# A change to a kernel

A Trainium2 kernel in raw Bass. Each change is traced through the code before it is run; then its result is given, and at the end why.

## The kernel

This version passes the check below.

~~~python
from contextlib import ExitStack
import concourse.bass as bass
from concourse import mybir
F32 = mybir.dt.float32
F32R = mybir.dt.float32r
I32 = mybir.dt.int32
ALU = mybir.AluOpType
ACT = mybir.ActivationFunctionType
P = 128
SLOTS = 27
PAD = 32
SPG = P // PAD
GROUPS = P // SPG
BATCH = 4
BANK = 512
GPB = 4
UNIT = 2 * GPB
SPAN = SLOTS // 2 + 1
PAIRS = SLOTS * (SLOTS - 1) // 2
PAIR_TILES = [(a, min(a + P, PAIRS)) for a in range(0, PAIRS, P)]
EARLY = 5
LATE = 3
LATE_FROM = 2
LATE_AT = ((0, 1), (0, 3), (1, 1))
LOOKUPS = EARLY + LATE
RING = 3
HOTS = 3
LOADED = 5
AHEAD = ((1, 1, 1, 1, 2), (1, 1, 1, 1, 1), (1, 1, 1, 1, 1))
WARM = 26
SPLIT_BEFORE = EARLY + 2
BEHIND = 1
GAP_CHUNKS = (4, 4)
def look_rows(vocabulary):
    return max(n for n in range(1, P + 1) if vocabulary % n == 0)
def pair_rows(dense_dim, order):
    def row(a, b):
        return dense_dim + a * (SLOTS - 1) - a * (a - 1) // 2 + b - a - 1
    feature = [0] + [f + 1 for f in order]
    rows = []
    for k in range(1, SPAN + 1):
        for c in range(SLOTS - 1):
            rows.append(row(*sorted(feature[s] for s in divmod(c * SLOTS + c + k, SLOTS))))
    return rows[:PAIRS]
def looked_slots(t):
    return EARLY if t < LATE_FROM else LOOKUPS
def dlrm_tower(nc, dense, ids, look_ids, tables, w_dense_a, w_pairs, w_dense_b, w2, columns, out):
    B, D = dense.shape
    L, T = LOOKUPS, len(tables)
    F = T - EARLY
    TILES = B // P
    N1, N2 = w2.shape
    C1, C2 = N1 // P, N2 // P
    LP = look_rows(tables[0].shape[0])
    LC = tables[0].shape[0] // LP
    BATCHES = [[range(a, min(a + BATCH, T)) for a in range(looked_slots(t), T, BATCH)] for t in range(TILES)]
    UNITS = GROUPS // UNIT
    assert D == P and T == SLOTS - 1
    def batches_before(t, j=0):
        return sum(len(b) for b in BATCHES[:t]) + j
    with ExitStack() as ctx:
        def sb(name, shape, dt=F32):
            return ctx.enter_context(nc.sbuf_tensor(name, shape, dt))
        def psum(name, shape):
            return ctx.enter_context(nc.psum_tensor(name, shape, F32))
        def sem(name):
            return ctx.enter_context(nc.semaphore(name))
        ids_sb = sb("ids_sb", [P, TILES, T], I32)
        look_ids_sb = sb("look_ids_sb", [P, L, B], I32)
        look_sb = sb("look_sb", [LP, LOADED, LC, D])
        row_of = sb("row_of", [LP, LC])
        look_hi = sb("look_hi", [LP, RING, LC, D], F32R)
        look_lo = sb("look_lo", [LP, RING, LC, D], F32R)
        minus_row = sb("minus_row", [LP, LC])
        distance = sb("distance", [LP, B])
        one_hot = sb("one_hot", [LP, HOTS, LC, B], F32R)
        dense_sb = sb("dense_sb", [P, TILES, D])
        early = sb("early", [P, 1 + L, B])
        rows = sb("rows", [P, 2, F, D])
        feats = sb("feats", [P, GROUPS, SPG, PAD])
        gram_sb = sb("gram_sb", [P, SLOTS, GROUPS])
        dots_pad = sb("dots_pad", [P, SLOTS + 1, PAD])
        dots = sb("dots", [P, (SLOTS + 1) * SLOTS])
        pairs = sb("pairs", [P, SPAN * (SLOTS - 1)])
        pairs_t = sb("pairs_t", [P, len(PAIR_TILES), P])
        h1 = sb("h1", [P, C1, P])
        h2 = sb("h2", [P, C2, P])
        y = sb("y", [1, B])
        ident = sb("ident", [P, P])
        wd_sb = sb("wd_sb", [P, 2, N1])
        wd_sum = sb("wd_sum", [P, N1])
        wp_sb = sb("wp_sb", [P, len(PAIR_TILES), N1])
        w2_sb = sb("w2_sb", [P, C1, N2])
        columns_sb = sb("columns_sb", [P, C1 + 2 * C2])
        b1_sb, b2_sb, w3_sb = (columns_sb[:, a:b] for a, b in ((0, C1), (C1, C1 + C2), (C1 + C2, C1 + 2 * C2)))
        turn_ps = psum("turn_ps", [P, 2, BATCH, P])
        gram_ps = psum("gram_ps", [P, 2 * UNIT // GPB, BANK])
        pair_ps = psum("pair_ps", [P, BANK])
        look_ps = psum("look_ps", [P, BANK])
        def h1_ps(c):
            return gram_ps[:, c, 0:P]
        def h2_ps(m):
            return (pair_ps if m == 0 else look_ps)[:, 0:P]
        assert C1 == 2 * UNIT // GPB and C2 == 2
        y_ps = pair_ps[0:1, P:2 * P]
        ids_loaded = sem("ids_loaded")
        look_ids_loaded = [sem(f"look_ids_loaded_{i}") for i in range(L)]
        dense_loaded = sem("dense_loaded")
        look_loaded = [sem(f"look_loaded_{i}") for i in range(L)]
        columns_loaded = sem("columns_loaded")
        dense_weights_loaded = sem("dense_weights_loaded")
        wd_summed = sem("wd_summed")
        weights_loaded = sem("weights_loaded")
        gathered = [sem(f"gathered_{f}") for f in range(F)]
        zeroed = sem("zeroed")
        ident_made = sem("ident_made")
        rows_numbered = sem("rows_numbered")
        rows_negated = sem("rows_negated")
        pads_zeroed = sem("pads_zeroed")
        dense_turned = sem("dense_turned")
        dense_kept = sem("dense_kept")
        early_placed = sem("early_placed")
        hot_made = sem("hot_made")
        distance_made = sem("distance_made")
        last_hot_made = sem("last_hot_made")
        hi_made = sem("hi_made")
        lo_made = sem("lo_made")
        looked = sem("looked")
        look_kept = sem("look_kept")
        turned = sem("turned")
        kept = sem("kept")
        gram_done = sem("gram_done")
        drawn_dve = sem("drawn_dve")
        drawn_act = sem("drawn_act")
        dots_turned = sem("dots_turned")
        dots_packed = sem("dots_packed")
        pairs_packed = sem("pairs_packed")
        pairs_turned = sem("pairs_turned")
        pairs_kept = sem("pairs_kept")
        l1_done = sem("l1_done")
        h1_kept = sem("h1_kept")
        l2_done = sem("l2_done")
        h2_kept = [sem(f"h2_kept_{m}") for m in range(C2)]
        l3_done = sem("l3_done")
        y_kept = sem("y_kept")
        y_stored = sem("y_stored")
        def turn_bank(t, j):
            return batches_before(t, j) % 2
        def keep_batch(copy, t, j):
            first, n = 1 + BATCHES[t][j][0], len(BATCHES[t][j])
            src = turn_ps[:, turn_bank(t, j), 0:n, :].rearrange("p f (s q) -> p s q f", s=SPG)
            return copy(feats[:, :, :, first:first + n].rearrange("p q s f -> p s q f"), src)
        def look_samples(i):
            return slice(0 if i < EARLY else LATE_FROM * P, B)
        def look_bank(i):
            samples = look_samples(i)
            bank = pair_ps if i < EARLY and i % 2 else look_ps
            return bank[:, 0:samples.stop - samples.start]
        def between(t, step):
            if t == TILES - 1:
                return [], []
            begin, n = sum(AHEAD[t][:step]), len(BATCHES[t + 1])
            end = begin + AHEAD[t][step] if step < len(AHEAD[t]) else n
            return [EARLY + e for e, at in enumerate(LATE_AT) if at == (t, step)], range(min(begin, n), min(end, n))
        def draw_block(copy, u, s):
            at = slice(s * PAD, (s + 1) * PAD)
            bank = (u % 2) * (UNIT // GPB)
            src = gram_ps[at, bank:bank + UNIT // GPB, 0:GPB * SPG * SLOTS].rearrange(
                "p h (l s c) -> p h l s c", l=GPB, s=SPG)[:, :, :, s, :]
            dst = gram_sb[at, :, u * UNIT:(u + 1) * UNIT].rearrange("p c (h l) -> p h l c", l=GPB)
            return copy(dst, src)
        def first_turned_after(i):
            n = len(BATCHES[0])
            skip = max(EARLY - n, BEHIND)
            return range(max(i - skip, 0), n if i == EARLY - 1 else max(i + 1 - skip, 0))
        block = ctx.enter_context(nc.Block())
        @block.sync
        def _(sp):
            sp.dma_start(ids_sb[:], ids.rearrange("(t p) f -> p t f", p=P)).then_inc(ids_loaded, 16)
            for i in range(L):
                sp.dma_start(look_ids_sb[:, i, :], look_ids[i].partition_broadcast(P)).then_inc(look_ids_loaded[i], 16)
                if i == SPLIT_BEFORE:
                    sp.wait_ge(gathered[F - 1], 16)
                if i >= LOADED:
                    sp.wait_ge(lo_made, i - LOADED + 1)
                sp.dma_start(look_sb[:, i % LOADED, :, :].rearrange("p k d -> p (k d)"),
                             tables[i].rearrange("(p k) d -> p (k d)", k=LC)).then_inc(look_loaded[i], 16)
                if i == 0:
                    sp.dma_start(dense_sb[:], dense.rearrange("(t p) d -> p t d", p=P)).then_inc(dense_loaded, 16)
                if i == EARLY - 1:
                    sp.dma_start(wd_sb[:, 0, :], w_dense_a).then_inc(dense_weights_loaded, 16)
                    sp.dma_start(wd_sb[:, 1, :], w_dense_b).then_inc(dense_weights_loaded, 16)
                    sp.dma_start(columns_sb[:], columns).then_inc(columns_loaded, 16)
            for i, (a, b) in enumerate(PAIR_TILES):
                sp.dma_start(wp_sb[0:b - a, i, :], w_pairs[a:b, :]).then_inc(weights_loaded, 16)
            sp.dma_start(w2_sb[:], w2.rearrange("(c p) n -> p c n", p=P)).then_inc(weights_loaded, 16)
            sp.wait_ge(y_kept, TILES)
            sp.dma_start(out.rearrange("b o -> o b"), y[:]).then_inc(y_stored, 16)
            sp.wait_ge(y_stored, 16)
        WEIGHTS = 16 * (1 + len(PAIR_TILES))
        @block.gpsimd
        def _(pool):
            nc.gpsimd.memset(ident[:], 0.0).then_inc(zeroed, 1)
            nc.gpsimd.iota(row_of[:], [[1, LC]], base=0, channel_multiplier=LC,
                           allow_small_or_imprecise_dtypes=True).then_inc(rows_numbered, 1)
            pool.wait_ge(zeroed, 1)
            nc.gpsimd.affine_select(out=ident[:], in_=ident[:], compare_op=ALU.not_equal, fill=1.0, base=0,
                                    pattern=[[-1, P]], channel_multiplier=1).then_inc(ident_made, 1)
            pool.wait_ge(ids_loaded, 16)
            for t in range(TILES):
                for j, which in enumerate(BATCHES[t]):
                    for f in which:
                        if t >= 1:
                            pool.wait_ge(gathered[f - EARLY], t * 16)
                        if t >= 2:
                            pool.wait_ge(turned, batches_before(t - 2, (f - looked_slots(t - 2)) // BATCH) + 1)
                        nc.gpsimd.indirect_dma_start(
                            out=rows[:, t % 2, f - EARLY, :], out_offset=None, in_=tables[f],
                            in_offset=bass.IndirectOffsetOnAxis(ap=ids_sb[:, t, f:f + 1], axis=0)
                        ).then_inc(gathered[f - EARLY], 16)
        @block.tensor
        def _(pe):
            def look_up(i):
                pe.wait_ge(hot_made, i + 1)
                if i < EARLY:
                    pe.wait_ge(last_hot_made, i + 1)
                pe.wait_ge(lo_made, i + 1)
                if i >= EARLY:
                    pe.wait_ge(look_kept, i)
                elif i >= 2:
                    pe.wait_ge(look_kept, i - 1)
                for k in range(LC):
                    for part in (look_hi, look_lo):
                        last = nc.tensor.matmul(look_bank(i), part[:, i % RING, k, :],
                                                one_hot[:, i % HOTS, k, look_samples(i)],
                                                start=(k == 0 and part is look_hi),
                                                stop=(k == LC - 1 and part is look_lo))
                last.then_inc(looked, 1)
            def turn(t, j):
                if batches_before(t, j) >= 2:
                    pe.wait_ge(kept, batches_before(t, j) - 1)
                for at, f in enumerate(BATCHES[t][j]):
                    pe.wait_ge(gathered[f - EARLY], (t + 1) * 16)
                    last = nc.tensor.transpose(turn_ps[:, turn_bank(t, j), at, :], rows[:, t % 2, f - EARLY, :],
                                               ident[:])
                last.then_inc(turned, 1)
            def gram(t):
                pe.wait_ge(kept, batches_before(t + 1))
                pe.wait_ge(early_placed, t + 1)
                for u in range(UNITS):
                    if u >= 2:
                        pe.wait_ge(drawn_dve, t * UNITS + u - 1)
                        pe.wait_ge(drawn_act, t * UNITS + u - 1)
                    for i in range(UNIT):
                        q = u * UNIT + i
                        at = i % GPB * SPG * SLOTS
                        dst = gram_ps[:, (u % 2) * (UNIT // GPB) + i // GPB, at:at + SPG * SLOTS]
                        last = nc.tensor.matmul(dst.rearrange("p (s c) -> p s c", s=SPG),
                                                feats[:, q, :, :].rearrange("p s c -> p (s c)"),
                                                feats[:, q, :, 0:SLOTS], start=True, stop=True)
                    last.then_inc(gram_done, 1)
            def layer1_dense(t, half):
                for c in range(half * C1 // 2, (half + 1) * C1 // 2):
                    drawn = t * UNITS + UNITS - 1 + c // (UNIT // GPB)
                    pe.wait_ge(drawn_dve, drawn)
                    pe.wait_ge(drawn_act, drawn)
                    nc.tensor.matmul(h1_ps(c), wd_sum[:, c * P:(c + 1) * P], early[:, 0, bass.ds(t * P, P)],
                                     start=True, stop=False)
            def turn_pairs(t):
                pe.wait_ge(pairs_packed, t + 1)
                for i, (a, b) in enumerate(PAIR_TILES):
                    last = nc.tensor.transpose(pair_ps[0:b - a, i * P:(i + 1) * P], pairs[:, a:b], ident[:])
                last.then_inc(pairs_turned, 1)
            def layer1_pairs(t):
                if t == 0:
                    pe.wait_ge(weights_loaded, WEIGHTS)
                for c in range(C1):
                    for i, (a, b) in enumerate(PAIR_TILES):
                        pe.wait_ge(pairs_kept, t * 2 + (1 if b - a == P else 2))
                        last = nc.tensor.matmul(h1_ps(c), wp_sb[0:b - a, i, c * P:(c + 1) * P],
                                                pairs_t[0:b - a, i, :], start=False,
                                                stop=(i == len(PAIR_TILES) - 1))
                    last.then_inc(l1_done, 1)
            def layer2(t):
                pe.wait_ge(look_kept, EARLY + sum(at <= (t, 3) for at in LATE_AT))
                for m in range(C2):
                    for c in range(C1):
                        if m == 0:
                            pe.wait_ge(h1_kept, t * C1 + c + 1)
                        last = nc.tensor.matmul(h2_ps(m), w2_sb[:, c, m * P:(m + 1) * P], h1[:, c, :],
                                                start=(c == 0), stop=(c == C1 - 1))
                    last.then_inc(l2_done, 1)
            def layer3(t):
                for m in range(C2):
                    pe.wait_ge(h2_kept[m], t + 1)
                    last = nc.tensor.matmul(y_ps, w3_sb[:, m:m + 1], h2[:, m, :], start=(m == 0), stop=(m == C2 - 1))
                last.then_inc(l3_done, 1)
            def ahead(t, step):
                late, batches = between(t, step)
                for i in late:
                    look_up(i)
                for j in batches:
                    turn(t + 1, j)
            pe.wait_ge(ident_made, 1)
            for _ in range(WARM):
                nc.tensor.transpose(pair_ps[:, 0:P], ident[:], ident[:])
            pe.wait_ge(dense_loaded, 16)
            for t in range(TILES):
                last = nc.tensor.transpose(turn_ps[:, 1, t, :], dense_sb[:, t, :], ident[:])
            last.then_inc(dense_turned, 1)
            for i in range(EARLY):
                look_up(i)
                if i == 0:
                    pe.wait_ge(dense_kept, 1)
                for j in first_turned_after(i):
                    turn(0, j)
            for t in range(TILES):
                gram(t)
                if t == 0:
                    pe.wait_ge(wd_summed, 1)
                layer1_dense(t, 0)
                ahead(t, 0)
                layer1_dense(t, 1)
                for step, do in enumerate((turn_pairs, layer1_pairs, layer2, layer3)):
                    ahead(t, 1 + step)
                    do(t)
                ahead(t, 5)
        @block.vector
        def _(dve):
            def make_hot(i, chunks=range(LC)):
                samples = look_samples(i)
                if chunks[0] == 0:
                    dve.wait_ge(look_ids_loaded[i], 16)
                    if i >= HOTS:
                        dve.wait_ge(looked, i - HOTS + 1)
                for k in chunks:
                    last = nc.vector.tensor_scalar(one_hot[:, i % HOTS, k, samples], look_ids_sb[0:LP, i, samples],
                                                   row_of[:, k:k + 1], None, ALU.is_equal)
                if chunks[-1] == (LC - 2 if i < EARLY else LC - 1):
                    last.then_inc(hot_made, 1)
            def make_lo(i):
                dve.wait_ge(hi_made, i + 1)
                nc.vector.tensor_tensor(look_lo[:, i % RING, :, :], look_sb[:, i % LOADED, :, :],
                                        look_hi[:, i % RING, :, :].bitcast(F32), ALU.subtract).then_inc(lo_made, 1)
            def tile(t):
                late = [i for i in range(SPLIT_BEFORE, L) if i == SPLIT_BEFORE + t]
                for u in range(UNITS):
                    dve.wait_ge(gram_done, t * UNITS + u + 1)
                    draw_block(nc.vector.tensor_copy, u, 0)
                    draw_block(nc.vector.tensor_copy, u, 1).then_inc(drawn_dve, 1)
                    for i in late:
                        if u < len(GAP_CHUNKS):
                            begin = sum(GAP_CHUNKS[:u])
                            make_hot(i, range(begin, begin + GAP_CHUNKS[u]))
                        elif u == len(GAP_CHUNKS):
                            make_lo(i)
                dve.wait_ge(drawn_dve, (t + 1) * UNITS)
                dve.wait_ge(drawn_act, (t + 1) * UNITS)
                nc.vector.transpose(dots_pad[:, 0:SLOTS, :].rearrange("p c f -> p (c f)"),
                                    gram_sb[:].rearrange("p c q -> p (c q)")).then_inc(dots_turned, 1)
                dve.wait_ge(dots_turned, t + 1)
                nc.vector.tensor_copy(dots[:].rearrange("p (c f) -> p c f", f=SLOTS),
                                      dots_pad[:, :, 0:SLOTS]).then_inc(dots_packed, 1)
                dve.wait_ge(dots_packed, t + 1)
                nc.vector.tensor_copy(pairs[:].rearrange("p (k c) -> p k c", k=SPAN),
                                      dots[:, 1:1 + (SLOTS - 1) * (SLOTS + 1)].rearrange(
                                          "p (c k) -> p k c", k=SLOTS + 1)[:, 0:SPAN, :]).then_inc(pairs_packed, 1)
                dve.wait_ge(pairs_turned, t + 1)
                whole = PAIRS // P
                nc.vector.tensor_copy(pairs_t[:, 0:whole, :],
                                      pair_ps[:, 0:whole * P].rearrange("p (i b) -> p i b", b=P)
                                      ).then_inc(pairs_kept, 1)
                rest = PAIRS - whole * P
                nc.vector.tensor_copy(pairs_t[0:rest, whole, :], pair_ps[0:rest, whole * P:(whole + 1) * P]
                                      ).then_inc(pairs_kept, 1)
                for c in range(C1):
                    dve.wait_ge(l1_done, t * C1 + c + 1)
                    nc.vector.tensor_scalar(h1[:, c, :], h1_ps(c), b1_sb[:, c:c + 1], 0.0,
                                            ALU.add, ALU.max).then_inc(h1_kept, 1)
                dve.wait_ge(l2_done, t * C2 + 1)
                nc.vector.tensor_scalar(h2[:, 0, :], h2_ps(0), b2_sb[:, 0:1], 0.0, ALU.add, ALU.max).then_inc(h2_kept[0], 1)
                dve.wait_ge(l3_done, t + 1)
                nc.vector.tensor_copy(y[:, bass.ds(t * P, P)], y_ps).then_inc(y_kept, 1)
            nc.vector.memset(feats[:, :, :, SLOTS:PAD], 0.0).then_inc(pads_zeroed, 1)
            nc.vector.memset(dots_pad[:, SLOTS, :], 0.0).then_inc(pads_zeroed, 1)
            dve.wait_ge(pads_zeroed, 2)
            dve.wait_ge(rows_numbered, 1)
            for i in range(SPLIT_BEFORE):
                make_hot(i, range(LC - 1 if i < EARLY else LC))
                make_lo(i)
            dve.wait_ge(dense_weights_loaded, 32)
            nc.vector.tensor_tensor(wd_sum[:], wd_sb[:, 0, :], wd_sb[:, 1, :], ALU.add).then_inc(wd_summed, 1)
            dve.wait_ge(columns_loaded, 16)
            for t in range(TILES):
                tile(t)
        @block.scalar
        def _(act):
            def make_hi(i):
                act.wait_ge(look_loaded[i], 16)
                if i >= RING:
                    act.wait_ge(looked, i - RING + 1)
                nc.scalar.copy(look_hi[:, i % RING, :, :], look_sb[:, i % LOADED, :, :]).then_inc(hi_made, 1)
            def make_last_hot(i):
                act.wait_ge(look_ids_loaded[i], 16)
                if i >= HOTS:
                    act.wait_ge(looked, i - HOTS + 1)
                if i >= 1:
                    act.wait_ge(last_hot_made, i)
                nc.scalar.activation(distance[:], look_ids_sb[0:LP, i, :], ACT.Abs,
                                     bias=minus_row[:, LC - 1:LC]).then_inc(distance_made, 1)
                act.wait_ge(distance_made, i + 1)
                nc.scalar.activation(one_hot[:, i % HOTS, LC - 1, :], distance[:], ACT.Relu,
                                     bias=1.0, scale=-1.0).then_inc(last_hot_made, 1)
            def keep_look(i):
                act.wait_ge(looked, i + 1)
                nc.scalar.copy(early[:, 1 + i, look_samples(i)], look_bank(i)).then_inc(look_kept, 1)
            def place_early(t):
                n = 1 + looked_slots(t)
                act.wait_ge(look_kept, looked_slots(t))
                nc.scalar.copy(feats[:, :, :, 0:n].rearrange("p q s f -> p s q f"),
                               early[:, 0:n, t * P:(t + 1) * P].rearrange("p f (s q) -> p s q f", s=SPG)
                               ).then_inc(early_placed, 1)
            def keep(t, j):
                act.wait_ge(turned, batches_before(t, j) + 1)
                keep_batch(nc.scalar.copy, t, j).then_inc(kept, 1)
            act.wait_ge(rows_numbered, 1)
            nc.scalar.activation(minus_row[:], row_of[:], ACT.Copy, scale=-1.0).then_inc(rows_negated, 1)
            act.wait_ge(rows_negated, 1)
            make_hi(0)
            make_last_hot(0)
            act.wait_ge(dense_turned, 1)
            nc.scalar.copy(early[:, 0, :].rearrange("p (t b) -> p t b", b=P), turn_ps[:, 1, :, :]).then_inc(dense_kept, 1)
            make_hi(1)
            make_last_hot(1)
            for i in range(EARLY):
                if i + 2 <= EARLY:
                    make_hi(i + 2)
                if i + 2 < EARLY:
                    make_last_hot(i + 2)
                keep_look(i)
                if i == EARLY - 1:
                    act.wait_ge(dense_kept, 1)
                    place_early(0)
                for j in first_turned_after(i):
                    keep(0, j)
            for i in range(EARLY + 1, SPLIT_BEFORE):
                make_hi(i)
            act.wait_ge(columns_loaded, 16)
            for t in range(TILES):
                for u in range(UNITS):
                    act.wait_ge(gram_done, t * UNITS + u + 1)
                    draw_block(nc.scalar.copy, u, 2)
                    draw_block(nc.scalar.copy, u, 3).then_inc(drawn_act, 1)
                    if u == 0 and SPLIT_BEFORE + t < L:
                        make_hi(SPLIT_BEFORE + t)
                for step in range(6):
                    if step == 4:
                        act.wait_ge(l2_done, (t + 1) * C2)
                        nc.scalar.activation(h2[:, 1, :], h2_ps(1), ACT.Relu, bias=b2_sb[:, 1:2]).then_inc(h2_kept[1], 1)
                    late, batches = between(t, step)
                    for i in late:
                        keep_look(i)
                    for j in batches:
                        keep(t + 1, j)
                    if step == 1 and t + 1 < TILES:
                        place_early(t + 1)
TABLES = SLOTS - 1
def kernel(**inputs):
    import numpy as np
    import concourse.bacc as bacc
    from concourse.bass_utils import run_bass_kernel_spmd
    w1 = np.asarray(inputs["W_top1"])
    dense = np.asarray(inputs["r_dense_features"])
    ids = np.asarray(inputs["ids"])
    B, D = dense.shape
    sizes = [inputs[f"tbl_{i}"].shape[0] for i in range(TABLES)]
    looked = [i for i in range(TABLES) if sizes[i] == min(sizes)][:LOOKUPS]
    order = looked + [i for i in range(TABLES) if i not in looked]
    arrays = {"dense": dense, "ids": ids[:, order], "look_ids": ids[:, looked].T}
    for i in range(TABLES):
        arrays[f"tbl_{i}"] = np.asarray(inputs[f"tbl_{i}"])
    arrays["w_dense_a"] = w1[:D]
    arrays["w_pairs"] = w1[pair_rows(D, order)]
    arrays["w_dense_b"] = w1[-D:]
    arrays["w2"] = np.asarray(inputs["W_top2"])
    arrays["columns"] = np.concatenate([np.asarray(inputs[name]).reshape(-1, P).T
                                        for name in ("b_top1", "b_top2", "W_top3")], axis=1)
    arrays = {name: np.ascontiguousarray(a) for name, a in arrays.items()}
    nc = bacc.Bacc("TRN2", target_bir_lowering=False, num_devices=1)
    aps = {name: nc.dram_tensor(name, a.shape, mybir.dt.from_np(a.dtype), kind="ExternalInput").ap()
           for name, a in arrays.items()}
    out = nc.dram_tensor("out", (B, 1), F32, kind="ExternalOutput").ap()
    dlrm_tower(nc, aps["dense"], aps["ids"], aps["look_ids"], [aps[f"tbl_{i}"] for i in order],
               aps["w_dense_a"], aps["w_pairs"], aps["w_dense_b"], aps["w2"], aps["columns"], out)
    result = run_bass_kernel_spmd(nc, [arrays], core_ids=[0])
    return result.results[0]["out"]
~~~

## The check

Each version is built for the chip and then run in the instruction-level simulator with its race detector on. The run must end, and the outputs must be finite and agree with the reference within bounds. A version can fail by a data race, a semaphore race, a deadlock, NaN or inf, wrong values, a read of memory that it has not written, or a refusal by the build. The simulator fills memory that was never written with NaN and refuses most reads of bytes that still belong to an earlier tile.

## Change 1, to the kernel above

~~~diff
--- before.py
+++ after.py
@@ -19,14 +19,14 @@
 PAIRS = SLOTS * (SLOTS - 1) // 2
 PAIR_TILES = [(a, min(a + P, PAIRS)) for a in range(0, PAIRS, P)]
 EARLY = 5
-LATE = 3
+LATE = 4
 LATE_FROM = 2
-LATE_AT = ((0, 1), (0, 3), (1, 1))
+LATE_AT = ((0, 1), (0, 3), (1, 1), (1, 3))
 LOOKUPS = EARLY + LATE
 RING = 3
 HOTS = 3
 LOADED = 5
-AHEAD = ((1, 1, 1, 1, 2), (1, 1, 1, 1, 1), (1, 1, 1, 1, 1))
+AHEAD = ((1, 1, 1, 1, 2), (1, 1, 1, 1, 1), (1, 1, 1, 2, 0))
 WARM = 26
 SPLIT_BEFORE = EARLY + 2
 BEHIND = 1
~~~

### Trace

1. The hunk changes three constants.
   - `LATE` goes 3 to 4, so `LOOKUPS` = L = 9. This touches `look_ids_sb`, `early`, `look_ids_loaded`, `look_loaded`, `looked_slots`, `BATCHES` and `order`.
   - `LATE_AT` gains `(1, 3)`, so lookup 8 runs at tile 1, step 3 (`look_bank`, `looked`, `look_kept`).
   - `AHEAD[2]` becomes (1,1,1,2,0), which moves tile 3's turns (`turn_ps`, `turned`, `kept`).

2. Shapes. `AHEAD` has three rows and `turn_ps[:, 1, t, :]` has four slots, which fits TILES = 4 and B = 512. T = 26 and F = 21. `GAP_CHUNKS` sums to 8, and `hot_made` for a late lookup fires only at chunk LC - 1, so LC = 8. The asserts give C1 = 4 and C2 = 2.

3. Does SBUF still hold it? Bytes per partition:
   - ids 416, look_ids 18432, look_sb 20480, row_of and minus_row 64, hi and lo 24576, distance 2048, one_hot 49152: 115168.
   - dense 2048, early 20480, rows 21504, feats 16384: 175584.
   - gram_sb 3456, dots_pad 3584, dots 3024, pairs 1456, pairs_t 1536: 188640.
   - h1 2048, h2 1024, y 2048, ident 512, weights 4096+2048+6144+4096, columns 32: 210688.

   The Trainium skill's SBUF page puts usable space at about 208 KiB, or 212992 bytes. The total fits with about 2,100 bytes left.

4. Does `AHEAD` still cover the batches? Tiles 0 and 1 start at 5 and have 6 batches each. Tiles 2 and 3 now start at 9: 9, 13, 17, 21, 25, which is 5 batches, the last holding one feature. `AHEAD[0]` sums to 6 and `AHEAD[1]` to 5. `AHEAD[2]` gives ranges 0, 1, 2, then 3–4, then empty, and step 5 is `range(5, 5)`. PE and ACT both take these from `between`, so every batch is turned and kept once.

5. Is lookup 8 produced? SP at i = 8 waits `lo_made` ≥ 4 and loads `look_sb` slot 3, whose previous user was lookup 3. ACT at tile 1, u = 0 runs `make_hi(8)`, waiting `looked` ≥ 6; lookup 5 ran at (0, 1). DVE at tile 1 has late = [8]: `make_hot(8)` over chunks 0–3 and 4–7, then `make_lo(8)`. The PE's `look_up(8)` waits `hot_made` ≥ 9, `lo_made` ≥ 9 and `look_kept` ≥ 8. All of these have producers ahead of it.

6. Does the consumer of lookup 8 sit after its keep? ACT, tile 1, walks the steps in order. At step 1, `between(1, 1)` gives late = [7], so `keep_look(7)` raises `look_kept` to 8, and then `keep(2, 1)` runs. Then `if step == 1 and t + 1 < TILES: place_early(t + 1)` calls `place_early(2)`.
   There, `looked_slots(2)` = 9 because 2 is not below `LATE_FROM`, so `act.wait_ge(look_kept, looked_slots(t))` demands 9.

7. Who can raise `look_kept` to 9? The only increment is `nc.scalar.copy(early[:, 1 + i, look_samples(i)], look_bank(i)).then_inc(look_kept, 1)` in `keep_look`, issued on ACT. Five early keeps plus lookups 5, 6 and 7 make 8. The ninth is `keep_look(8)`, reached at `between(1, 3)`, two steps further along the same ACT stream. The wait at step 1 stands in front of the only instruction that can satisfy it. No other engine increments this semaphore.

8. Comparison with the old constants: `looked_slots(2)` was 8 and lookup 7 was kept at (1, 1) just before `place_early(2)`, so 8 was reached in time. Tile 0's `place_early(1)` needs only 5 and passes.

9. What do the others do? PE at tile 1 passes `turn_pairs` and `layer1_pairs`, subject to its turn waits. For batch 2 of tile 2, `kept` must cover the batch two back, already kept. The next turn, batch 3 at step 3, needs batch 1's keep, which ACT performed at step 1, so `look_up(8)` and that turn can run. `layer2(1)` then waits `look_kept` ≥ 5 + 4 = 9 and stops. DVE stops on `l2_done`, SP on `y_kept` ≥ 4, and Pool can do nothing to release ACT.

10. Remaining places. `early` has 10 rows and feature index 9 fits. Bank `look_ps` for lookup 8 is guarded by `look_kept` ≥ 8. Whether nine tables share the minimum size is not printed; with fewer, `look_ids[8]` would not exist, which leaves a little doubt before the run.

11. Forecast: the build should place everything, and the run should stop in tile 1 with ACT waiting in `place_early(2)` for a `look_kept` count that only its own later `keep_look(8)` can supply. This holds on every schedule, because the wait and the increment are on one in-order stream. The expected failure is a deadlock.

Verdict before the run: it deadlocks (chance of passing: 2 in 100).

### Result

The version deadlocked.

~~~text
DeadlockException: Deadlock detected!
simulate(): machine quiescent with 27 timeline(s) still parked — deadlock:
  core 0 I-1350: parked on SemWait { wait: SyncWait { sync_type: semaphore, id: 172, ant_name: Some("l2_done"), wait_mode: sem_ge_imm, wait_value: Some(3), wait_reg: None }, receive_overhead_ns: 7 }
  core 0 I-1555: parked on SemWait { wait: SyncWait { sync_type: semaphore, id: 159, ant_name: Some("look_kept"), wait_mode: sem_ge_imm, wait_value: Some(9), wait_reg: None }, receive_overhead_ns: 8 }
[cut]
~~~

## Trying a fix

Steps 6, 7 and 9 found this fault. `l2_done` ≥ 3 is DVE's wait in tile 1; `look_kept` ≥ 9 fits both `place_early(2)` and `layer2(1)`, and the cut message does not say which. A repair must place after `keep_look(8)`; moving the call to step 3 keeps the new schedule.

~~~diff
--- before.py
+++ after.py
@@ -463,5 +463,5 @@
                     for j in batches:
                         keep(t + 1, j)
-                    if step == 1 and t + 1 < TILES:
+                    if step == 3 and t + 1 < TILES:
                         place_early(t + 1)
 TABLES = SLOTS - 1
~~~

At tile 1, step 3, ACT issues `keep_look(8)` before `place_early(2)`, so `look_kept` can reach 9. Every `gram_done` of the tile is already waited for, so `feats` is free, and the next `gram` still waits for `early_placed`. `layer2` needs only the keep, so the later placement blocks nothing. No buffer grows. The remaining risk is a fault beyond tile 1 that the deadlock hid; the slot and bank guards of lookup 8 count correctly. Chance of passing: 93 in 100.

The patched version passed the check.

The patched version passed, which confirms that with the placement at step 3 the wait for nine keeps is met and no later fault was hidden. It was not run on a chip. The patch cures the fault and keeps four late lookups and the new `AHEAD`. It gives up the earlier placement at step 1, also in tiles 0 and 2, whose placements count no keep issued after step 1. Moving the call to step 3 in tile 1 alone would spare those, untested.

## Why change 1 failed

The rule comes from the code: a wait ahead of its only increment on one in-order stream never ends. Before the change, `place_early(2)` demanded 8, and lookup 7 was kept at (1, 1) just before it on the same stream. The Trainium skill's PSUM page calls ScalarE queues strict FIFO, so a chip would hang too.

The trace in hindsight. The forecast was right. Steps 6 and 7 decided it and hold, and step 9 also foresaw where the tensor and Vector engines stop. The SBUF total of 210688 bytes and the batch counts recount correctly. Step 10's doubt about nine tables of the smallest size is settled: the build went ahead, and the patched version passed with nine lookups. Step 2 inferred LC = 8, B = 512 and TILES = 4, since the input shapes are not printed.

To carry over. When a schedule table gains an entry that raises a counted wait, check that every increment it now needs from the waiting engine's own stream is issued before the wait, and that none it needs from another stream depends on passing that wait. Include waits at a hard-coded step such as `step == 1`.
